# A change to a kernel

A Trainium2 kernel in raw Bass. Each change is traced through the code before it is run; then its result is given, and at the end why.

## The inputs

From the reference program:

~~~python
kernel_name = 'mk_xattn_seq_d4_seqx_r8_3c2079'
~~~

The reference program's inputs, by name, type and shape:

~~~text
x: float32 [8, 128, 256]
ctx_2048: float32 [8, 128, 256]
mask_Bx1xSxS2_ff0: float32 [8, 1, 128, 128]
mask_1x1xSxS2_fc1: float32 [1, 1, 128, 128]
mask_Bx1xSxS2_ff1: float32 [8, 1, 128, 128]
L0_xattn_Wqkv0: float32 [3072, 128]
L0_xattn_Wqkv1: float32 [3072, 128]
L0_xattn_Winj0: float32 [3072, 128]
L0_xattn_Winj1: float32 [3072, 128]
L0_xattn_Wo: float32 [128, 1024]
L0_xattn_bo: float32 [128]
L0_xattn_r_w_bias: float32 [16, 64]
L1_xattn_Wq: float32 [256, 256]
L1_xattn_bq: float32 [256]
L1_xattn_Wk: float32 [256, 64]
L1_xattn_bk: float32 [64]
L1_xattn_Wv: float32 [256, 64]
L1_xattn_bv: float32 [64]
L1_xattn_Wo: float32 [256, 256]
L1_xattn_bo: float32 [256]
L1_xattn_gamma: float32 [256]
L1_xattn_beta: float32 [256]
L2_xattn_ln1_scale: float32 [256]
L2_xattn_ln1_offset: float32 [256]
L2_xattn_wq1: float32 [256, 2048]
L2_xattn_bq1: float32 [2048]
L2_xattn_wk1: float32 [256, 2048]
L2_xattn_bk1: float32 [2048]
L2_xattn_wv1: float32 [256, 2048]
L2_xattn_bv1: float32 [2048]
L2_xattn_wo1: float32 [2048, 256]
L2_xattn_bo1: float32 [256]
L2_xattn_bias_k1: float32 [1, 1, 16, 128]
L2_xattn_bias_v1: float32 [1, 1, 16, 128]
L2_xattn_ln2_scale: float32 [256]
L2_xattn_ln2_offset: float32 [256]
L2_xattn_wq2: float32 [256, 2048]
L2_xattn_bq2: float32 [2048]
L2_xattn_wk2: float32 [256, 2048]
L2_xattn_bk2: float32 [2048]
L2_xattn_wv2: float32 [256, 2048]
L2_xattn_bv2: float32 [2048]
L2_xattn_wo2: float32 [2048, 256]
L2_xattn_bo2: float32 [256]
L2_xattn_bias_k2: float32 [1, 1, 16, 128]
L2_xattn_bias_v2: float32 [1, 1, 16, 128]
L2_xattn_ln_mlp_scale: float32 [256]
L2_xattn_ln_mlp_offset: float32 [256]
L2_xattn_w_fc1: float32 [256, 1024]
L2_xattn_b_fc1: float32 [1024]
L2_xattn_w_fc2: float32 [1024, 256]
L2_xattn_b_fc2: float32 [256]
L3_xattn_ln1_s: float32 [256]
L3_xattn_ln1_b: float32 [256]
L3_xattn_w_qkv: float32 [256, 768]
L3_xattn_b_qkv: float32 [768]
L3_xattn_w_ao: float32 [256, 256]
L3_xattn_b_ao: float32 [256]
L3_xattn_ln2_s: float32 [256]
L3_xattn_ln2_b: float32 [256]
L3_xattn_w_q: float32 [256, 256]
L3_xattn_b_q: float32 [256]
L3_xattn_w_kv: float32 [256, 512]
L3_xattn_b_kv: float32 [512]
L3_xattn_w_co: float32 [256, 256]
L3_xattn_b_co: float32 [256]
L3_xattn_ln3_s: float32 [256]
L3_xattn_ln3_b: float32 [256]
L3_xattn_w1: float32 [256, 1024]
L3_xattn_b1: float32 [1024]
L3_xattn_w2: float32 [1024, 256]
L3_xattn_b2: float32 [256]
~~~

## The kernel

This version passes the check below. Parts that the changes do not touch are left out, as marked.

~~~python
from contextlib import ExitStack
import numpy as np
import concourse.bass as bass
from concourse import mybir
F32 = mybir.dt.float32
F32R = mybir.dt.float32r
ALU = mybir.AluOpType
ACT = mybir.ActivationFunctionType
AX = mybir.AxisListType
P = 128
B = 8
D = 256
KC = D // P
T = B * P
NPAIR = 8
# ... lines 16 to 28 left out
class Shared:
    def __init__(self, nc, ctx, ins):
        self.nc, self.ctx, self.ins = nc, ctx, ins
        self.shared = {}
        def sb(name, shape, dtype=F32):
            return ctx.enter_context(nc.sbuf_tensor(name, shape, dtype))
        def alias(parts, size, name, shape):
            with ExitStack() as inner:
                out = [inner.enter_context(nc.sbuf_tensor(n, dims, F32)) for n, dims in parts]
            out.append(sb(name, shape, F32R))
            if size > int(np.prod(shape[1:])):
# ... lines 40 to 50 stand in the diff
        self.wS = sb("split_pair_weights", [P, 2, 3 * KC * D], F32R)
        self.x = sb("x_residual", [P, B, D])
        self.hT = sb("hT", [P, KC, T])
        self.cT = sb("ctxT", [P, KC, T])
        self.v = sb("v", [P, B, D])
        self.E = sb("probs", [P, 4, 1024])
        self.PT = sb("probsT", [P, 2, 1024])
        self.cx = sb("ctx_small", [P, 2, D])
        self.hn = sb("normalised", [P, 4, D])
        self.wA = sb("weights_a", [P, 2048])
        self.wB = sb("weights_b", [P, 2 * D + 2])
        self.w1 = sb("w_fc1", [P, KC, 1024])
        self.rows = sb("bias_rows", [P, len(ROWS), D])
        self.mask = sb("mask", [P, B, P])
        self.amask = sb("additive_mask", [P, B, P])
        self.st = sb("stats", [P, 256])
        self.cols = sb("bias_cols", [P, NCOLS])
        self.eps = sb("eps", [P, 2])
        self.consts = sb("consts", [P, 128 + 128 + 16 + 8])
        self.ident = self.consts[:, 0:128]
        self.mean_mat = self.consts[:, 128:256]
# ... lines 72 to 78 stand in the diff
        return self.rows[:, ROWS.index(name), :]
    def col(self, name):
        at, n = COLS[name]
        return self.cols[:, at:at + n]
    def counts(self, kind, **totals):
# ... lines 84 to 91 left out
    def sem(self, name):
        return self.ctx.enter_context(self.nc.semaphore(name))
# ... lines 94 to 101 left out
class Ring:
    def __init__(self, kinds, depth):
        self.kinds, self.depth = kinds, depth
    def before(self, n, i):
        m = n - self.depth
        if m < 0:
            if isinstance(i, int) and i == 0:
                return None
            m, i = m + len(self.kinds), i - 1
        kind = self.kinds[m]
        return kind, i * self.kinds.count(kind) + self.kinds[:m + 1].count(kind)
PAIRS = [(0, 0), (0, 1), (1, 0)]
PARTS = [(c, *pair) for c in range(KC) for pair in PAIRS]
class Layer0:
    SCALE = 64 ** -0.5
    QK = [(q, half, chunk) for q in range(2) for half in range(2) for chunk in range(2)]
    PACK = 12 * P + 1
    def __init__(self, g):
        self.g = g
        s = g.sem
        self.z_loaded = s("l0_z_loaded")
        self.u_loaded = s("l0_u_loaded")
        self.consts_loaded = s("l0_consts_loaded")
# ... lines 125 to 131 stand in the diff
        self.src_lo = s("l0_inputs_low_ready")
        self.w_hi = s("l0_weights_high_ready")
        self.w_lo = s("l0_weights_low_ready")
        self.qk_hi = s("l0_q_k_high_ready")
        self.qk_lo = s("l0_q_k_low_ready")
        self.v_full = s("l0_values_in_bank")
        self.v_ready = s("l0_values_ready")
        self.t_full = s("l0_t_bank_full")
        self.pt0 = s("l0_probsT_half0_ready")
        self.pt1 = s("l0_probsT_half1_ready")
        self.c_full = s("l0_c_bank_full")
        self.ctx = s("l0_ctx_ready")
        self.acc_done = s("l0_acc_units_done")
        self.nmax = s("l0_negmax_ready")
        self.rec = s("l0_recip_ready")
        self.norm0 = s("l0_probs_half0_normalised")
        self.norm1 = s("l0_probs_half1_normalised")
# ... lines 149 to 152 left out
        self.f_var = s("l0_var_ready")
        self.f_sd = s("l0_std_ready")
        self.f_rs = s("l0_rstd_ready")
        self.x_done = s("l0_output_ready")
        self.z = g.x[:, :, :]
# ... lines 158 to 164 stand in the diff
        self.ws = [g.wS[:, k, 0:8 * P].rearrange("p (q m o) -> p q m o", q=2, m=4) for k in range(2)]
        self.rwb = g.wA[:, 12 * P:12 * P + 1]
        self.wo = g.wB[:, 0:P]
        self.E = g.E[:, :, :].rearrange("p n (i h l) -> p n i h l", i=2, h=2)
        self.PT = g.PT[:, :, :].rearrange("p n (j h l) -> p n j h l", j=2, h=2)
        self.st = g.st[:, 0:64].rearrange("p (k n i h) -> p k n i h", k=4, n=4, i=2)
        self.bo = g.col("l0_bo")
        self.eps = g.eps[:, 0:1]
    def load_inputs(self, e):
        g, ins = self.g, self.g.ins
        e.dma_start(g.wA[:, 0:self.PACK], ins["l0_w"][0]).then_inc(self.w_loaded, 16)
        e.dma_start(self.z, ins["x_dbl"].rearrange("p (b l) -> p b l", b=B)).then_inc(self.z_loaded, 16)
        e.dma_start(self.u, ins["ctx_dbl"].rearrange("p (b l) -> p b l", b=B)).then_inc(self.u_loaded, 16)
        e.dma_start(g.consts[:, :], ins["consts"]).then_inc(self.consts_loaded, 16)
# ... lines 179 to 181 left out
        e.dma_start(g.rows[:, :, :].rearrange("p r n -> p (r n)"),
                    ins["rows"].broadcast_to([P, len(ROWS) * D])).then_inc(self.rest_loaded, 16)
    def sp(self, e):
        g, ins = self.g, self.g.ins
        def pair(p):
            e.wait_ge(self.v_ready, 8 * p)
            e.wait_ge(self.qk_lo, 8 * p)
            e.dma_start(g.wA[:, 0:self.PACK], self.at(ins["l0_w"], p)).then_inc(self.w_loaded, 16)
            e.wait_ge(self.acc_done, 8 * p)
            e.dma_start(self.wo, self.at(ins["l0_wo"], p)).then_inc(self.wo_loaded, 16)
        with e.Fori(1, NPAIR) as p:
            pair(p)
    @staticmethod
    def at(array, p):
# ... lines 196 to 213 stand in the diff
                for i, (m, kw, ks) in enumerate(PARTS):
                    mm = e.matmul(bank[n % 2][:, :], self.ws[kw][:, q, 2 * chunk + m, :],
                                  self.zu[m][ks][:, bs, ls], start=i == 0, stop=i == len(PARTS) - 1)
                mm.then_inc(self.s_full, 1)
        def project_v(b, p):
            if b >= 2:
                e.wait_ge(self.v_ready, 8 * p + b - 1)
            elif not (isinstance(p, int) and p == 0):
                e.wait_ge((self.pt1, self.ctx)[b], 8 * p)
            for j in range(2):
                for m, src in enumerate((self.z, self.u)):
                    mm = e.matmul((g.pT, g.pC)[b % 2][:, j * P:j * P + P], src[:, b, j * P:j * P + P],
# ... lines 226 to 237 stand in the diff
                e.wait_ge(self.norm0, 8 * p + u + 1)
                e.wait_ge(self.norm1, 8 * p + u + 1)
                if u == 0:
                    e.wait_ge(self.v_ready, 8 * p + 7)
                if not (isinstance(p, int) and p == 0 and u == 0):
                    e.wait_ge(self.pt1, 8 * p + u)
            else:
                e.wait_ge(self.pt0, 8 * p + u + 1)
            for h in range(2):
                for it in range(2):
# ... lines 248 to 266 stand in the diff
                e.wait_ge(self.wo_loaded, 16 * (p + 1))
            e.matmul(g.acc[u // 2][:, (u % 2) * D:(u % 2) * D + D], self.wo, g.cx[:, u % 2, :],
                     start=first and u % 2 == 0, stop=True, skip_group_check=True)\
                .then_inc(self.acc_done, 1)
        def steps(slots, p, first):
            for s in slots:
                for it in range(2):
                    if s < B:
                        scores(s, it, p)
                    if s < 2:
# ... lines 277 to 284 stand in the diff
            e.wait_ge(sem, 16)
        for b in range(4):
# ... lines 287 to 293 stand in the diff
                steps([B + t], p - 1, first)
                project_qk(p, [2 * t, 2 * t + 1])
            for b in range(4):
                project_v(b, p)
            steps(range(B), p, False)
# ... lines 299 to 316 left out
    def act(self, e):
        g = self.g
        bank = g.pS
        def high_sources():
            for half in range(2):
                for m, src in enumerate((self.z, self.u)):
                    if half == 0:
                        e.wait_ge((self.z_loaded, self.u_loaded)[m], 16)
                    for b in (4 * half, 4 * half + 2):
                        e.activation(self.zu[m][0][:, b:b + 2, :], src[:, b:b + 2, :], ACT.Copy)\
                            .then_inc(self.src_hi, 1)
        def high_weights(k):
            ws = slice(4 * P * k, 4 * P * (k + 1))
            e.activation(g.wS[:, 0, ws], g.wA[:, ws], ACT.Copy).then_inc(self.w_hi, 1)
        def high_qk(p, groups=range(8)):
            for n in groups:
                q, half, chunk = self.QK[n]
                e.wait_ge(self.s_full, 24 * p + n + 1)
                src = bank[n % 2][:, :].rearrange("p (b l) -> p b l", b=4)
                bs, ls = slice(4 * half, 4 * half + 4), slice(chunk * P, chunk * P + P)
# ... lines 337 to 348 stand in the diff
            e.wait_ge(self.s_full, 24 * p + 8 + 2 * u + it + 1)
            if not isinstance(p, int) or p > 0 or u >= 4:
# ... lines 351 to 357 stand in the diff
        def evacuate_t(u, p):
            e.wait_ge(self.t_full, 16 * p + 2 * u + 2)
            e.activation(self.PT[:, u % 2, 1, :, :], g.pT[:, :].rearrange("p (h l) -> p h l", h=2),
                         ACT.Copy).then_inc(self.pt1, 1)
        def steps(slots, p, more):
            for s in slots:
                if s < B:
                    exps(s, 0, p)
                if 0 <= s - 2 < B:
                    evacuate_t(s - 2, p)
                if s < B:
                    exps(s, 1, p)
# ... lines 370 to 388 left out
        for c in range(4):
            e.wait_ge(self.f_xc, c + 1)
            e.activation(g.sm[:, c, :], self.xs(c), ACT.Square).then_inc(self.f_sq, 1)
# ... lines 392 to 394 left out
        self.std(e, 3)
    def std(self, e, c):
        e.wait_ge(self.f_var, c + 1)
        e.activation(self.g.E[:, c, 0:512], self.var_bank(c)[:, :], ACT.Sqrt, bias=self.eps)\
            .then_inc(self.f_sd, 1)
    def dve(self, e):
        g = self.g
# ... lines 402 to 409 stand in the diff
            e.reciprocal(self.st[:, 3, u % 4, it, :], self.st[:, 2, u % 4, it, :])\
                .then_inc(self.rec, 1)
        def normalise(u, p):
            e.wait_ge(self.rec, 16 * p + 2 * u + 2)
            for h in range(2):
                i = e.tensor_scalar(self.E[:, u % 4, 1, h, :], self.E[:, u % 4, 1, h, :],
                                    self.st[:, 3, u % 4, 1, h:h + 1], None, ALU.mult)
            i.then_inc(self.norm1, 1)
        def evacuate_t(u, p):
            e.wait_ge(self.t_full, 16 * p + 2 * u + 1)
            e.tensor_copy(self.PT[:, u % 2, 0, :, :], g.pT[:, :].rearrange("p (h l) -> p h l", h=2))\
                .then_inc(self.pt0, 1)
        def evacuate_c(u, p):
            e.wait_ge(self.c_full, 8 * p + u + 1)
            if not (isinstance(p, int) and p == 0 and u < 2):
                e.wait_ge(self.acc_done, 8 * p + u - 1)
            e.tensor_copy(g.cx[:, u % 2, :], g.pC[:, 0:D]).then_inc(self.ctx, 1)
        def evacuate_v(b, p):
            e.wait_ge(self.v_full, 8 * p + b + 1)
            e.tensor_copy(g.v[:, b, :], (g.pT, g.pC)[b % 2][:, 0:D]).then_inc(self.v_ready, 1)
        def steps(slots, p):
            for s in slots:
                if s < B:
                    maxes(s, 0, p)
                if 0 <= s - 2 < B:
                    evacuate_t(s - 2, p)
                if 0 <= s - 1 < B:
                    reciprocals(s - 1, 1, p)
# ... lines 438 to 440 left out
                if s < B:
                    reciprocals(s, 0, p)
                    maxes(s, 1, p)
                if s < 2:
                    evacuate_v(5 + 2 * s, p)
                if 0 <= s - 3 < B:
                    evacuate_c(s - 3, p)
# ... lines 448 to 455 stand in the diff
                    i = e.scalar_tensor_tensor(out=self.q[1][:, bs, ls], in0=src, scalar=self.rwb,
# ... lines 457 to 470 stand in the diff
                evacuate_v(b, p)
            steps(range(B), p)
        n = 0
        for half in range(2):
            for m, src in enumerate((self.z, self.u)):
                for b in (4 * half, 4 * half + 2):
                    e.wait_ge(self.src_hi, n + 1)
                    e.tensor_tensor(self.zu[m][1][:, b:b + 2, :], src[:, b:b + 2, :],
                                    self.zu[m][0][:, b:b + 2, :].bitcast(F32), ALU.subtract)\
# ... lines 480 to 496 left out
        for c in range(4):
            e.wait_ge(self.f_mean, c + 1)
            e.tensor_tensor(self.xs(c), self.xs(c), g.acc[c][:, :], ALU.subtract)\
                .then_inc(self.f_xc, 1)
        for c in range(4):
            e.wait_ge(self.f_sd, c + 1)
            e.reciprocal(g.PT[:, c % 2, 0:512], g.E[:, c, 0:512]).then_inc(self.f_rs, 1)
            e.wait_ge(self.f_rs, c + 1)
            e.wait_ge(self.f_sq, c + 1)
            e.tensor_tensor(self.xs(c), self.xs(c), g.PT[:, c % 2, 0:512], ALU.mult)\
                .then_inc(self.x_done, 2)
            if c >= 1:
                e.wait_ge(self.x_done, 2 * c)
    def pool(self, e):
        g = self.g
        def low_weights(k):
# ... lines 513 to 534 stand in the diff
                e.tensor_tensor(self.E[:, u % 4, 0, :, :], self.E[:, u % 4, 0, :, :],
                                self.st[:, 3, u % 4, 0, :].unsqueeze(2).broadcast_to([P, 2, D]),
                                ALU.mult).then_inc(self.norm0, 1)
                if more and u >= 4:
                    e.wait_ge(self.w_hi, 2 * p + 3 + (u - 4) // 2)
                    low_weights(u - 4)
# ... lines 541 to 552 left out
def row_rstd(s, e, k):
    two = slice(2 * k, 2 * k + 2)
    wait(e, s.aggr, 2 * k + 2)
    e.tensor_scalar(s.ve[:, two], s.mv[:, two, 1], s.eps, None, ALU.add).then_inc(s.veps.sem, 1)
# ... lines 557 to 559 left out
class NormT:
    def __init__(self, g, name, dst, x_ready, prev, norm=None, split=False):
        self.g, self.dst, self.x_ready, self.prev, self.norm = g, dst, x_ready, prev, norm
# ... lines 563 to 572 left out
        self.eps = 1e-5
# ... lines 574 to 606 left out
    def pe(self, e):
        g = self.g
        for sem, value in self.prev:
            wait(e, sem, value)
        for b in range(B):
# ... lines 612 to 617 left out
            for c in range(KC):
                src = g.hn[:, b % 4, c * P:c * P + P] if self.norm else g.x[:, b, c * P:c * P + P]
                mm = e.transpose(self.banks[b % 2][:, c * P:c * P + P], src, g.ident)
            mm.then_inc(self.t_full.sem, 1)
    def act(self, e):
        g = self.g
        for b in range(B):
            wait(e, self.t_full, b + 1)
            bank = self.banks[b % 2]
            if self.norm:
                scale, offset = self.norm
# ... lines 629 to 639 left out
    def high(self, e, b):
        wait(e, self.done, b + 1)
        ts = slice(b * P, b * P + P)
        e.activation(self.g.split[:, 1, 0, :, ts], self.dst[:, :, ts], ACT.Copy).then_inc(self.hi.sem, 1)
# ... lines 644 to 647 left out
class SplitContext:
# ... lines 649 to 654 left out
    def act(self, e):
        g = self.g
        for sem, value in self.free:
            wait(e, sem, value)
        for c in range(KC):
            for half in range(2):
                ts = slice(half * HALF, half * HALF + HALF)
                e.activation(g.split[:, 0, 0, c, ts], g.cT[:, c, ts], ACT.Copy).then_inc(self.hi, 1)
    def dve(self, e):
        g = self.g
        for c in range(KC):
            for half in range(2):
                ts = slice(half * HALF, half * HALF + HALF)
                e.wait_ge(self.hi, 2 * c + half + 1)
                e.tensor_tensor(g.split[:, 0, 1, c, ts], g.cT[:, c, ts],
                                g.split[:, 0, 0, c, ts].bitcast(F32), ALU.subtract).then_inc(self.lo, 1)
    def drained(self):
        return [(self.lo, 4)]
class Project:
# ... lines 674 to 676 left out
        self.srcs, self.ws, self.bs = (kv_src, q_src), (wk, wq), (bk, bq)
        self.kv_src, self.wv, self.bv, self.groups = kv_src, wv, bv, groups
# ... lines 679 to 686 left out
    def project(self, e, which):
        n = 4 * which
        for half in range(2):
# ... lines 690 to 692 left out
            for m in range(2):
                if n >= 4:
                    wait(e, self.qk, n - 3)
                for c in range(KC):
                    mm = e.matmul(self.banks[n % 4][:, :], self.ws[which][:, c, m * P:m * P + P],
                                  self.srcs[which][:, c, half * HALF:half * HALF + HALF],
                                  start=c == 0, stop=c == KC - 1)
                mm.then_inc(self.full.sem, 1)
                n += 1
    def pe(self, e):
        for sem, value in self.half_prev + self.w_loaded:
# ... lines 704 to 708 left out
        for b in range(B):
# ... lines 710 to 713 left out
            for c in range(KC):
                mm = e.matmul(self.banks[b % 4][:, 0:width], self.kv_src[:, c, b * P:b * P + P],
                              self.wv[:, c, :], start=c == 0, stop=c == KC - 1)
            mm.then_inc(self.full.sem, 1)
    def evacuate(self, e, which):
        n, dst = 4 * which, (self.kT, self.qT)[which]
        for half in range(2):
            for m in range(2):
                wait(e, self.full, n + 1)
                e.activation(dst[:, m, half * HALF:half * HALF + HALF], self.banks[n % 4][:, :],
                             ACT.Identity, bias=self.bs[which][:, m:m + 1]).then_inc(self.qk.sem, 1)
# ... lines 725 to 739 left out
        for sem, value in self.prev:
# ... lines 741 to 746 left out
class SmallHeads:
    def __init__(self, g, name, project, hd, scale, multiply, masks_ready):
        self.g, self.hd, self.scale, self.multiply = g, hd, scale, multiply
        self.keys_ready = [(project.qk, 4)]
        self.q_ready = [(project.qk, 8)]
        self.v_ready = [(project.vs, B), (project.ones, 2)]
# ... lines 753 to 769 left out
        self.km = g.km[:, :, :].rearrange("p n (j t) -> p n j t", j=4)
        self.sm = g.sm[:, :, :].rearrange("p n (j t) -> p n j t", j=4)
        self.E = g.E[:, :, 0:512].rearrange("p n (j t) -> p n j t", j=4)
        self.PT = g.PT[:, :, 0:512].rearrange("p n (j t) -> p n j t", j=4)
# ... lines 774 to 783 left out
    def pool(self, e):
        for sem, value in self.keys_ready:
            wait(e, sem, value)
        for n in range(self.N + 2):
# ... lines 788 to 790 left out
            if n < self.N:
                b, _, m, h = self.unit(n)
                if n >= 3:
                    wait(e, self.s_full, n - 2)
                e.tensor_tensor(self.km[:, n % 3], self.kT[:, m, b * P:b * P + P].unsqueeze(1)
                                .broadcast_to([P, 4, P]),
                                self.heads[:, h:h + 4].unsqueeze(2).broadcast_to([P, 4, P]),
                                ALU.mult).then_inc(self.keys.sem, 1)
# ... lines 799 to 810 left out
    def pe(self, e):
        g = self.g
        for sem, value in self.q_ready:
            wait(e, sem, value)
        for s in range(self.N + 4):
            if s < self.N:
# ... lines 817 to 821 left out
                e.matmul(self.bS[n % 2][:, :], self.qT[:, m, b * P:b * P + P], self.km[:, n % 3],
                         start=True, stop=True).then_inc(self.s_full.sem, 1)
            n = s - 3
            if 0 <= n < self.N:
# ... lines 826 to 828 left out
                for j in range(4):
                    mm = e.transpose(self.bT[n % 2][:, j * P:j * P + P], self.E[:, n % 4, j, :],
                                     g.ident)
                mm.then_inc(self.t_full.sem, 1)
            n = s - 4
            if 0 <= n < self.N:
                b, gr, _, _ = self.unit(n)
                if n == 0:
                    for sem, value in self.v_ready:
# ... lines 838 to 841 left out
                for j in range(4):
                    mm = e.matmul(self.bC[n % 2][:, j * P:j * P + P], self.PT[:, n % 2, j, :],
                                  self.vx[:, b, 0 if self.hd == 8 else gr, :], start=True, stop=True)
                mm.then_inc(self.c_full.sem, 1)
    def act(self, e):
        for s in range(self.N + 2):
            n = s - 2
            if n >= 0:
                wait(e, self.t_full, n + 1)
                e.activation(self.PT[:, n % 2], self.bT[n % 2][:, :]
                             .rearrange("p (j t) -> p j t", j=4), ACT.Copy).then_inc(self.pt.sem, 1)
            n = s
            if n < self.N:
# ... lines 855 to 857 left out
                for j in range(4):
                    i = e.activation(self.E[:, n % 4, j, :], self.sm[:, n % 4, j, :], ACT.Exp,
                                     bias=self.mn[:, n % 4, j:j + 1], scale=-1.0)
                i.then_inc(self.exp.sem, 1)
    def dve(self, e):
        g, hd = self.g, self.hd
        for sem, value in self.masks_ready:
            wait(e, sem, value)
        for s in range(self.N + 5):
            n = s
            if n < self.N:
                b = self.unit(n)[0]
                wait(e, self.s_full, n + 1)
# ... lines 871 to 883 left out
            if n >= 0:
                b, gr, _, _ = self.unit(n)
                bank = self.bC[n % 2]
                wait(e, self.c_full, n + 1)
# ... lines 888 to 892 left out
                src = bass.AP(tensor=bank, offset=first, ap=[[512, P], [step, 4], [1, hd]])
                e.tensor_tensor(g.v[:, b, 4 * hd * gr:4 * hd * (gr + 1)]
                                .rearrange("p (j d) -> p j d", j=4), src,
                                self.rc[:, n % 4, :].unsqueeze(2).broadcast_to([P, 4, hd]),
                                ALU.mult).then_inc(self.done.sem, 1)
    def drained(self):
        return [(self.done, self.N), (self.pt, self.N)]
class OutProject:
# ... lines 901 to 917 left out
    def pe(self, e):
        g = self.g
        for sem, value in self.prev + self.w_loaded:
            wait(e, sem, value)
        for s in range(B + 1):
            if s < B:
# ... lines 924 to 926 left out
                for c in range(KC):
                    mm = e.transpose(self.bT[b % 2][:, c * P:c * P + P], g.v[:, b, c * P:c * P + P],
                                     g.ident)
                mm.then_inc(self.t_full.sem, 1)
            b = s - 1
            if b >= 0:
# ... lines 933 to 935 left out
                for c in range(KC):
                    mm = e.matmul(self.bO[b % 2][:, 0:D], g.cx[:, b % 2, c * P:c * P + P],
                                  self.wo[:, c, :], start=c == 0, stop=c == KC - 1)
                mm.then_inc(self.o_full.sem, 1)
    def act(self, e):
        g = self.g
        for b in range(B):
# ... lines 943 to 945 left out
            e.activation(g.cx[:, b % 2, :], self.bT[b % 2][:, 0:D], ACT.Copy).then_inc(self.cx.sem, 1)
# ... lines 947 to 955 left out
class NormRows:
    def __init__(self, g, name, x_ready, eps, gamma, beta):
        self.g, self.x_ready, self.eps, self.gamma, self.beta = g, x_ready, eps, gamma, beta
# ... lines 959 to 968 left out
    def dve(self, e):
        g = self.g
        for k in range(GROUPS + 1):
            if k < GROUPS:
                row_stats(self, e, k)
                for b in (2 * k, 2 * k + 1):
                    wait(e, self.aggr, b + 1)
                    e.scalar_tensor_tensor(out=g.x[:, b, :], in0=g.x[:, b, :],
                                           scalar=self.mv[:, b, 0:1], in1=self.gamma,
                                           op0=ALU.subtract, op1=ALU.mult).then_inc(self.scaled.sem, 1)
            if k >= 1:
                wait(e, self.rstd, k)
                for b in (2 * k - 2, 2 * k - 1):
                    wait(e, self.scaled, b + 1)
                    e.scalar_tensor_tensor(out=g.x[:, b, :], in0=g.x[:, b, :],
                                           scalar=self.rs[:, b:b + 1], in1=self.beta,
                                           op0=ALU.mult, op1=ALU.add).then_inc(self.x.sem, 1)
# ... lines 986 to 988 left out
class Mlp:
# ... lines 990 to 999 left out
    def load(self, e):
        g = self.g
        for sem, value in self.w_free:
            wait(e, sem, value)
        e.dma_start(g.w1[:, :, :], g.ins[self.ins_names[0]]).then_inc(self.w_loaded.sem, 16)
        e.dma_start(g.w2[:, :, :], g.ins[self.ins_names[1]]).then_inc(self.w_loaded.sem, 16)
# ... lines 1006 to 1010 left out
    def pe(self, e):
# ... lines 1012 to 1014 left out
        for half in range(2):
            for sem, value in (self.half_prev, self.prev)[half]:
                wait(e, sem, value)
            for f in range(8):
                if n >= 4:
                    wait(e, self.gelu, n - 3)
                for c in range(KC):
                    mm = e.matmul(g.acc[n % 4][:, :], g.w1[:, c, f * P:f * P + P],
                                  g.hT[:, c, half * HALF:half * HALF + HALF],
                                  start=c == 0, stop=c == KC - 1)
                mm.then_inc(self.f_full.sem, 1)
                n += 1
        for b in range(B):
# ... lines 1028 to 1030 left out
            for f in range(8):
                mm = e.matmul(self.bO[b % 4][:, 0:D], self.gT[:, f, b * P:b * P + P], g.w2[:, f, :],
                              start=f == 0, stop=f == 7)
            mm.then_inc(self.o_full.sem, 1)
    def act(self, e):
        n = 0
        for half in range(2):
            for f in range(8):
                wait(e, self.f_full, n + 1)
                e.activation(self.gT[:, f, half * HALF:half * HALF + HALF], self.g.acc[n % 4][:, :],
                             self.func, bias=self.b1[:, f:f + 1]).then_inc(self.gelu.sem, 1)
# ... lines 1042 to 1051 left out
class CrossAttention:
    SCALE = 128 ** -0.5
# ... lines 1054 to 1070 left out
        self.bias = g.wA[:, 3 * KC * D:self.PACK]
# ... lines 1072 to 1075 left out
        self.E = g.E[:, :, 0:2 * (P + 1)].rearrange("p n (h t) -> p n h t", h=2)
        self.PT = g.PT[:, :, 0:D].rearrange("p n (h t) -> p n h t", h=2)
        self.st = g.st[:, 192:224].rearrange("p (k n h) -> p k n h", k=4, n=4)
        self.qb = g.st[:, 224:226]
        self.ring = Ring(["act"] * 16, 2)
    def sp(self, e):
        at = Layer0.at
        w, rows, wo = self.sources()
        with e.Fori(1, NPAIR) as p:
            wait(e, self.v_ready, 8 * p)
# ... lines 1086 to 1090 left out
    def load_first(self, e):
        w, rows, wo = self.sources()
        for sem, value in self.w_free:
            wait(e, sem, value)
        self.load_w(e, w[0:1].rearrange("a p n -> (a p) n"), rows[0:1])
        for sem, value in self.wo_free:
# ... lines 1097 to 1103 left out
    def project(self, e, which, p=0):
        g = self.g
        if which == 0:
            wait(e, self.w_lo, 2 * p + 1)
        n = 4 * which
        for half in range(2):
# ... lines 1110 to 1112 left out
            for h in range(2):
                self.claim(e, n, p)
                for i, (c, kw, ks) in enumerate(PARTS):
                    mm = e.matmul(g.pS[n % 2][:, :], self.w[:, kw, 1 - which, c, h * P:h * P + P],
                                  g.split[:, which, ks, c, half * HALF:half * HALF + HALF],
                                  start=i == 0, stop=i == len(PARTS) - 1)
                mm.then_inc(self.s_full.sem, 1)
                n += 1
    def claim(self, e, n, p):
        need = self.ring.before(n, p)
        if need is not None:
            wait(e, self.s_free, need[1])
    def evacuate(self, e, which, p=0):
        n = 4 * which
        for half in range(2):
            for h in range(2):
                wait(e, self.s_full, 16 * p + n + 1)
                bank = self.g.pS[n % 2]
# ... lines 1131 to 1139 left out
                i.then_inc(self.s_free.sem, 1)
# ... lines 1141 to 1143 left out
    def pe(self, e):
        g = self.g
        bank = g.pS
        def project_v(b, p):
            if b >= 2:
                wait(e, self.v_ready, 8 * p + b - 1)
            elif not (isinstance(p, int) and p == 0):
                wait(e, (self.pt, self.ctx)[b], 8 * p)
            if b == 0:
                wait(e, self.w_lo, 2 * p + 2)
            for i, (c, kw, ks) in enumerate(PARTS):
                mm = e.matmul((g.pT, g.pC)[b % 2][:, 0:D], g.split[:, 0, ks, c, b * P:b * P + P],
                              self.w[:, kw, 2, c, :], start=i == 0, stop=i == len(PARTS) - 1)
            mm.then_inc(self.v_full.sem, 1)
        def scores(u, p):
            self.claim(e, 8 + u, p)
            if u == 0:
                wait(e, self.s_free, 16 * p + 8)
                wait(e, self.bk, 2 * p + 2)
            for h in range(2):
                mm = e.matmul(bank[u % 2][:, h * (P + 1):(h + 1) * (P + 1)],
                              self.qT[:, h, u * P:u * P + P], self.kT[:, h, u, :],
                              start=True, stop=True)
            mm.then_inc(self.s_full.sem, 1)
        def transposes(u, p):
            wait(e, self.norm, 8 * p + u + 1)
            if u == 0:
                wait(e, self.v_ready, 8 * p + 7)
            if not (isinstance(p, int) and p == 0 and u == 0):
                wait(e, self.pt, 8 * p + u)
            for h in range(2):
                mm = e.transpose(g.pT[:, h * P:h * P + P], self.E[:, u % 4, h, 0:P], g.ident)
            mm.then_inc(self.t_full.sem, 1)
        def context(u, p):
            wait(e, self.pt, 8 * p + u + 1)
            if u == 0:
                wait(e, self.v_ready, 8 * p + 8)
            if not (isinstance(p, int) and p == 0 and u == 0):
                wait(e, self.ctx, 8 * p + u)
            for h in range(2):
                mm = e.matmul(g.pC[:, h * P:h * P + P], g.v[:, u, h * P:h * P + P],
                              self.PT[:, u % 2, h, :], start=True, stop=True)
            mm.then_inc(self.c_full.sem, 1)
        def output(u, p, first):
            wait(e, self.ctx, 8 * p + u + 1)
            if u == 0:
                wait(e, self.wo_loaded, 16 * (p + 1))
            for h in range(2):
                mm = e.matmul(g.acc[u // 2][:, (u % 2) * D:(u % 2) * D + D],
# ... lines 1193 to 1195 left out
            mm.then_inc(self.acc_done.sem, 1)
# ... lines 1197 to 1225 left out
    def act(self, e):
        g = self.g
        bank = g.pS
        def exps(u, p):
            wait(e, self.nmax, 8 * p + u + 1)
            if not isinstance(p, int) or p > 0 or u >= 4:
                wait(e, self.t_full, 8 * p + u - 3)
                wait(e, self.norm, 8 * p + u - 3)
            for h in range(2):
                i = e.activation(self.E[:, u % 4, h, :], bank[u % 2][:, h * (P + 1):(h + 1) * (P + 1)],
                                 ACT.Exp, bias=self.st[:, 1, u % 4, h:h + 1],
                                 accum_out=self.st[:, 2, u % 4, h:h + 1])
            i.then_inc(self.s_free.sem, 1)
        def evacuate_t(u, p):
            wait(e, self.t_full, 8 * p + u + 1)
            e.activation(self.PT[:, u % 2], g.pT[:, 0:D].rearrange("p (h t) -> p h t", h=2),
                         ACT.Copy).then_inc(self.pt.sem, 1)
# ... lines 1243 to 1257 left out
    def dve(self, e):
        g = self.g
        bank = g.pS
        bias_v = self.bias_v.unsqueeze(2).broadcast_to([P, 2, P])
        def evacuate_v(b, p):
# ... lines 1263 to 1266 left out
            e.tensor_tensor(g.v[:, b, :], (g.pT, g.pC)[b % 2][:, 0:D], g.bv[:, 0, :], ALU.add)\
                .then_inc(self.v_ready.sem, 1)
        def maxes(u, p):
            wait(e, self.s_full, 16 * p + 8 + u + 1)
            e.tensor_reduce(self.st[:, 1, u % 4, :], bank[u % 2][:, 0:2 * (P + 1)]
                            .rearrange("p (h t) -> p h t", h=2), AX.X, ALU.max, negate=True)\
                .then_inc(self.nmax.sem, 1)
        def normalise(u, p):
            wait(e, self.s_free, 16 * p + 8 + u + 1)
# ... lines 1276 to 1324 left out
        for sem, value in self.prev:
# ... lines 1326 to 1333 left out
    def high(self, e, start, end):
# ... lines 1335 to 1399 left out
        for sem, value in self.free:
            wait(e, sem, value)
        for dst, src in self.loads:
# ... lines 1403 to 1413 left out
        for sem, value in self.loaded + self.free:
# ... lines 1415 to 1513 left out
        for sem, value in self.prev:
# ... lines 1515 to 1547 left out
def layout(a):
# ... lines 1549 to 1566 left out
    w, wo, rows = [], [], []
    for i in "12":
# ... lines 1569 to 1571 left out
        bias = np.stack([n(k).reshape(NPAIR, 2, P) for k in ("bq", "bk", "bias_k")])
# ... lines 1573 to 1589 left out
    rows = {"l1_bv": np.concatenate([f["L1_xattn_bv"], np.zeros(D - 64, np.float32)]),
# ... lines 1591 to 1599 left out
        np.eye(P, dtype=np.float32), np.full((P, P), 1.0 / P, np.float32),
# ... lines 1601 to 1613 left out
~~~

## The check

Each version is built for the chip and then run in the instruction-level simulator with its race detector on. The run must end, and the outputs must be finite and agree with the reference within bounds. A version can fail by a data race, a semaphore race, a deadlock, NaN or inf, wrong values, a read of memory that it has not written, or a refusal by the build. The simulator fills memory that was never written with NaN and refuses most reads of bytes that still belong to an earlier tile.

## Change 1, to the kernel above

~~~diff
--- before.py
+++ after.py
@@ -40,11 +40,11 @@
                 sb(name + "_rest", [P, size - int(np.prod(shape[1:]))])
             return out
         self.big, self.split = alias([("big", [P, 8192])], 8192, "split_sources", [P, 2, 2, KC, T])
-        self.w2, self.wC, self.kz_hi = alias([("w_fc2", [P, 8, D]), ("weights_c", [P, 2048])], 4096,
-                                             "l0_keys_high", [P, 4096])
-        self.sm, self.km, self.bv, self.kz_lo = alias(
-            [("masked_scores", [P, 4, 512]), ("masked_keys", [P, 3, 512]),
-             ("value_bias_rows", [P, 2, D])], 4096, "l0_keys_low", [P, 4096])
+        self.w2, self.wC, self.k_parts = alias([("w_fc2", [P, 8, D]), ("weights_c", [P, 2048])], 4096,
+                                               "l0_keys_parts", [P, 2, 2 * T])
+        self.sm = sb("masked_scores", [P, 4, 512])
+        self.km = sb("masked_keys", [P, 3, 512])
+        self.bv = sb("value_bias_rows", [P, 2, D])
         self.qT, self.kT, self.q_parts = alias(
             [("qT", [P, 2 * T]), ("kT", [P, 2 * B * (P + 1)])], 2 * T + 2 * B * (P + 1),
             "l0_queries_parts", [P, 2, 2 * T])
@@ -72,7 +72,8 @@
         self.head8 = self.consts[:, 256:272]
         self.head16 = self.consts[:, 272:280]
         self.acc = [ctx.enter_context(nc.psum_tensor(f"acc{i}", [P, 512], F32)) for i in range(4)]
-        self.pS = [ctx.enter_context(nc.psum_tensor(f"pS{i}", [P, 512], F32)) for i in range(2)]
+        self.scores = ctx.enter_context(nc.psum_tensor("pS", [P, 2, 512], F32))
+        self.pS = [self.scores[:, i, :] for i in range(2)]
         self.pT = ctx.enter_context(nc.psum_tensor("pT", [P, 512], F32))
         self.pC = ctx.enter_context(nc.psum_tensor("pC", [P, 512], F32))
     def row(self, name):
@@ -125,7 +126,7 @@
         self.rest_loaded = s("l0_biases_and_context_loaded")
         self.w_loaded = s("l0_pair_weights_loaded")
         self.wo_loaded = s("l0_wo_loaded")
-        self.consts_set = s("l0_key_zeros_set")
+        self.consts_set = s("l0_eps_set")
         self.s_full = s("l0_s_bank_full")
         self.s_free = s("l0_s_bank_free_by_act")
         self.src_hi = s("l0_inputs_high_ready")
@@ -158,7 +159,8 @@
         self.u = g.hT[:, :, :].rearrange("p c t -> p (c t)").rearrange("p (b l) -> p b l", b=B)
         flat = [[g.split[:, m, k, :, :].rearrange("p c t -> p (c t)") for k in range(2)] for m in range(2)]
         self.zu = [[a.rearrange("p (b l) -> p b l", b=B) for a in parts] for parts in flat]
-        self.kz = [a[:, :].rearrange("p (b h l) -> p b h l", b=B, h=2) for a in (g.kz_hi, g.kz_lo)]
+        self.k = [g.k_parts[:, k, :].rearrange("p (b l) -> p b l", b=B) for k in range(2)]
+        self.S = g.scores[:, :, :].rearrange("p h (i l) -> p h i l", i=2)
         self.q = [g.q_parts[:, k, :].rearrange("p (b l) -> p b l", b=B) for k in range(2)]
         self.v = g.v[:, :, :].rearrange("p b (j n) -> p b j n", j=2)
         self.w = g.wA[:, 0:12 * P].rearrange("p (q m o) -> p q m o", q=3, m=4)
@@ -196,18 +198,16 @@
         return array[bass.ds(p, 1)].rearrange("a p n -> (a p) n")
     def pe(self, e):
         g = self.g
-        ring = Ring(["dve"] * 8 + ["act"] * 16, 2)
         bank = g.pS
-        def claim(n, p):
-            need = ring.before(n, p)
-            if need is not None:
-                e.wait_ge({"dve": self.qk_lo, "act": self.s_free}[need[0]], need[1])
         def project_qk(p, groups=range(8)):
             if groups[0] == 0:
                 e.wait_ge(self.w_lo, 4 * (p + 1))
             for n in groups:
                 q, half, chunk = self.QK[n]
-                claim(n, p)
+                if n >= 2:
+                    e.wait_ge(self.qk_lo, 8 * p + n - 1)
+                elif not (isinstance(p, int) and p == 0):
+                    e.wait_ge(self.s_free, 16 * p)
                 if isinstance(p, int) and p == 0 and n < 3:
                     e.wait_ge(self.src_lo, 4 if n < 2 else 8)
                 bs, ls = slice(4 * half, 4 * half + 4), slice(chunk * P, chunk * P + P)
@@ -226,12 +226,15 @@
                                   self.w[:, 2, 2 * j + m, :], start=m == 0, stop=m == 1)
             mm.then_inc(self.v_full, 1)
         def scores(u, it, p):
-            claim(8 + 2 * u + it, p)
-            if (u, it) == (0, 0):
+            if u == 0:
                 e.wait_ge(self.qk_lo, 8 * p + 8)
+            else:
+                e.wait_ge(self.s_free, 16 * p + 2 * u + it - 1)
             for i, (kq, kk) in enumerate(PAIRS):
-                mm = e.matmul(bank[it][:, :], self.q[kq][:, u, it * P:it * P + P],
-                              self.kz[kk][:, u, :, :], start=i == 0, stop=i == len(PAIRS) - 1)
+                for h in range(2):
+                    rows = slice(64 * h, 64 * h + 64)
+                    mm = e.matmul(self.S[:, h, it, :], self.q[kq][rows, u, it * P:it * P + P],
+                                  self.k[kk][rows, u, :], start=i == 0, stop=i == len(PAIRS) - 1)
             mm.then_inc(self.s_full, 1)
         def transposes(u, jt, p):
             if jt == 0:
@@ -248,19 +251,18 @@
                     mm = e.transpose(g.pT[:, (2 * h + it) * P:(2 * h + it + 1) * P],
                                      self.E[:, u % 4, it, h, jt * P:jt * P + P], g.ident)
             mm.then_inc(self.t_full, 1)
-        def context(u, h, p):
-            if h == 0:
-                if u == 0:
-                    e.wait_ge(self.v_ready, 8 * p + 8)
-                e.wait_ge(self.pt0, 8 * p + u + 1)
-                e.wait_ge(self.pt1, 8 * p + u + 1)
-                if not (isinstance(p, int) and p == 0 and u == 0):
-                    e.wait_ge(self.ctx, 8 * p + u)
+        def context(u, p):
+            if u == 0:
+                e.wait_ge(self.v_ready, 8 * p + 8)
+            e.wait_ge(self.pt0, 8 * p + u + 1)
+            e.wait_ge(self.pt1, 8 * p + u + 1)
+            if not (isinstance(p, int) and p == 0 and u == 0):
+                e.wait_ge(self.ctx, 8 * p + u)
             for j in range(2):
-                mm = e.matmul(g.pC[64 * h:64 * h + 64, 0:D], self.v[:, u, j, 64 * h:64 * h + 64],
-                              self.PT[:, u % 2, j, h, :], start=j == 0, stop=j == 1)
-            if h == 1:
-                mm.then_inc(self.c_full, 1)
+                for h in range(2):
+                    mm = e.matmul(g.pC[64 * h:64 * h + 64, 0:D], self.v[:, u, j, 64 * h:64 * h + 64],
+                                  self.PT[:, u % 2, j, h, :], start=j == 0, stop=j == 1)
+            mm.then_inc(self.c_full, 1)
         def output(u, p, first):
             e.wait_ge(self.ctx, 8 * p + u + 1)
             if u == 0:
@@ -277,8 +279,8 @@
                         project_v(4 + 2 * s + it, p)
                     if 0 <= s - 2 < B:
                         transposes(s - 2, it, p)
-                    if 0 <= s - 3 < B:
-                        context(s - 3, it, p)
+                    if it == 0 and 0 <= s - 3 < B:
+                        context(s - 3, p)
                 if 0 <= s - 4 < B:
                     output(s - 4, p, first)
         for sem in (self.w_loaded, self.z_loaded, self.u_loaded):
@@ -287,7 +289,6 @@
             project_v(b, 0)
         project_qk(0)
         e.wait_ge(self.consts_loaded, 16)
-        e.wait_ge(self.consts_set, 6)
         steps(range(B), 0, True)
         def pair(p, first):
             for t in range(4):
@@ -337,12 +338,7 @@
                 if q == 0:
                     i = e.activation(self.q[0][:, bs, ls], src, ACT.Identity, bias=self.rwb)
                 else:
-                    for h in range(2):
-                        rows = slice(64 * h, 64 * h + 64)
-                        i = e.activation(self.kz[0][rows, bs, h, ls], src[rows], ACT.Copy,
-                                         scale=self.SCALE)
-                        if h == 0:
-                            i.then_inc(self.qk_hi, 1)
+                    i = e.activation(self.k[0][:, bs, ls], src, ACT.Copy, scale=self.SCALE)
                 i.then_inc(self.qk_hi, 1)
         def exps(u, it, p):
             e.wait_ge(self.nmax, 16 * p + 2 * u + it + 1)
@@ -351,7 +347,7 @@
                 e.wait_ge(self.t_full, 16 * p + 2 * (u - 4) + 2)
                 e.wait_ge((self.norm0, self.norm1)[it], 8 * p + u - 3)
             for h in range(2):
-                i = e.activation(self.E[:, u % 4, it, h, :], bank[it][:, h * D:h * D + D], ACT.Exp,
+                i = e.activation(self.E[:, u % 4, it, h, :], self.S[:, h, it, :], ACT.Exp,
                                  bias=self.st[:, 1, u % 4, it, h:h + 1],
                                  accum_out=self.st[:, 2, u % 4, it, h:h + 1])
             i.then_inc(self.s_free, 1)
@@ -402,8 +398,7 @@
         bank = g.pS
         def maxes(u, it, p):
             e.wait_ge(self.s_full, 24 * p + 8 + 2 * u + it + 1)
-            e.tensor_reduce(self.st[:, 1, u % 4, it, :],
-                            bank[it][:, :].rearrange("p (h l) -> p h l", h=2), AX.X, ALU.max,
+            e.tensor_reduce(self.st[:, 1, u % 4, it, :], self.S[:, :, it, :], AX.X, ALU.max,
                             negate=True).then_inc(self.nmax, 1)
         def reciprocals(u, it, p):
             e.wait_ge(self.s_free, 16 * p + 2 * u + it + 1)
@@ -448,8 +443,7 @@
         def low_qk(p, groups=range(8)):
             for n in groups:
                 q, half, chunk = self.QK[n]
-                high = 12 * p + (n if q == 0 else 4 + 2 * (n - 4))
-                e.wait_ge(self.qk_hi, high + 1)
+                e.wait_ge(self.qk_hi, 8 * p + n + 1)
                 src = bank[n % 2][:, :].rearrange("p (b l) -> p b l", b=4)
                 bs, ls = slice(4 * half, 4 * half + 4), slice(chunk * P, chunk * P + P)
                 if q == 0:
@@ -457,14 +451,9 @@
                                                in1=self.q[0][:, bs, ls].bitcast(F32),
                                                op0=ALU.add, op1=ALU.subtract)
                 else:
-                    for h in range(2):
-                        rows = slice(64 * h, 64 * h + 64)
-                        if h == 1:
-                            e.wait_ge(self.qk_hi, high + 2)
-                        i = e.scalar_tensor_tensor(out=self.kz[1][rows, bs, h, ls], in0=src[rows],
-                                                   scalar=self.SCALE,
-                                                   in1=self.kz[0][rows, bs, h, ls].bitcast(F32),
-                                                   op0=ALU.mult, op1=ALU.subtract)
+                    i = e.scalar_tensor_tensor(out=self.k[1][:, bs, ls], in0=src, scalar=self.SCALE,
+                                               in1=self.k[0][:, bs, ls].bitcast(F32),
+                                               op0=ALU.mult, op1=ALU.subtract)
                 i.then_inc(self.qk_lo, 1)
         def pair(p):
             for b in range(4):
@@ -513,22 +502,11 @@
             ws = slice(2 * P * k, 2 * P * (k + 1))
             e.tensor_tensor(g.wS[:, 1, ws], g.wA[:, ws], g.wS[:, 0, ws].bitcast(F32), ALU.subtract)\
                 .then_inc(self.w_lo, 1)
-        def zeros(a, h):
-            return a[64 - 64 * h:128 - 64 * h, :, h, :].bitcast(F32)
-        for n, (dst, value) in enumerate(((self.eps, 1e-5), (g.eps[:, 1:2], -0.5),
-                                          (zeros(self.kz[0], 0), 0.0), (zeros(self.kz[0], 1), 0.0))):
-            if n:
-                e.wait_ge(self.consts_set, n)
-            e.memset(dst, value).then_inc(self.consts_set, 1)
-        e.wait_ge(self.consts_set, 4)
+        e.memset(self.eps, 1e-5).then_inc(self.consts_set, 1)
+        e.memset(g.eps[:, 1:2], -0.5).then_inc(self.consts_set, 1)
         for k in range(4):
             e.wait_ge(self.w_hi, k // 2 + 1)
             low_weights(k)
-        e.wait_ge(self.w_lo, 4)
-        e.memset(zeros(self.kz[1], 0), 0.0).then_inc(self.consts_set, 1)
-        e.wait_ge(self.consts_set, 5)
-        e.memset(zeros(self.kz[1], 1), 0.0).then_inc(self.consts_set, 1)
-        e.wait_ge(self.consts_set, 6)
         def pair(p, more):
             for u in range(B):
                 e.wait_ge(self.rec, 16 * p + 2 * u + 1)
~~~

### Trace

1. Hunks in order.
 - Allocation: `kz_hi`/`kz_lo` go; `k_parts` [P, 2, 2*T] lies over `w2`/`wC`; `sm`, `km`, `bv` become plain tensors.
 - PSUM: `pS0`, `pS1` become one tensor `pS` [P, 2, 512]; `g.pS[i]` is now a view.
 - `consts_set` is renamed. `self.k` replaces `self.kz`; `self.S` views the scores as p h i l.
 - `pe`: the `claim` ring becomes explicit waits on `qk_lo` and `s_free`; `scores` writes `self.S[:, h, it, :]` with 64-row operands; `context` does both heads at once; the wait for `consts_set` 6 goes.
 - `act`: `high_qk` writes full-height keys with one increment; `exps` reads `self.S[:, h, it, :]`.
 - `dve`: `maxes` reads `self.S[:, :, it, :]`; `low_qk` waits on `8 * p + n + 1` and writes `self.k[1]`.
 - `pool`: the zero memsets go; two eps memsets remain.

2. Space. `k_parts` is 2 * 2048 fp32 = 4096 words, 16 KiB, equal to `w2` (2048 words) plus `wC` (2048). `sm` 2048 + `km` 1536 + `bv` 512 = 4096 words, the size the `kz_lo` alias had. SBUF does not grow. PSUM: `acc` 4 banks, `pS` 4 KiB = 2 banks, `pT` 1, `pC` 1, total 8. It fits.

3. Are the new key bytes written before they are read? `self.k[0]` is [P, 8, 256]. `high_qk` for q = 1 runs n = 4..7 over half and chunk, so it covers b 0..7 and l 0..255 on all partitions. `low_qk` covers `self.k[1]` likewise. `scores` at u = 0 waits `qk_lo >= 8p + 8`, met after the last low part, and each low part waits for its high part. The zero halves are no longer needed, because the contraction takes rows 64h..64h+63 of both operands. The operands agree in start partition (0 or 64), so nothing unwritten is read here.

4. `qk_hi` count. Formerly it was 4 + 8 = 12 per pair; now 8. `low_qk` waits 8p + n + 1: n = 0 gives 1, n = 7 gives 8, and p = 1, n = 0 gives 9. This agrees with one `then_inc` per n.

5. `consts_set` now reaches 2. The removed waits are 1..6 in `pool` and 6 in `pe`. Whether a left-out line still waits for more cannot be seen. The two memsets touch different columns, so they need no order between them.

6. `project_qk` waits. n = 0, 1 at p >= 1 wait `s_free >= 16p`, so every exp of the previous pair is done, and each exp followed its max through `nmax`. n = 2 waits `qk_lo >= 8p + 1`: the low part of n = 0 has left bank 0. n = 7 waits 8p + 6, the low part of n = 5. Within this phase bank n % 2 has one user at a time, since `low_qk` follows `high_qk`. Closed.

7. `context`. Head h writes partitions 64h..64h+63 of `pC`, now j outer and h inner. Two groups are open at once in one bank, but in different quadrants. The Trainium skill's PSUM page says groups in different quadrants of one bank are independent, and `start` clears bits only in the quadrants written. The column tiles differ and the row tile is the full 128, so no two row tiles share the bank. Fine.

8. Row tiles in `scores`. h = 0 uses rows 0..63, h = 1 rows 64..127: different row tiles, which may run together. `self.S[:, h, ...]` is the h-th 2 KiB of `pS`, so h = 0 writes bank 0 and h = 1 writes bank 1. Two row tiles do not meet in a bank. The increment sits on the last matmul (h = 1, i = 2), and matmuls complete in program order, so `s_full` covers both heads.

9. What does `it` select now? `rearrange("p h (i l) -> p h i l", i=2)` gives columns 256*it..256*it+255 of the bank. So (u, 0) and (u, 1) lie in the same two banks, in different column halves. Before the change `bank[it]` put them in different banks. Question: do the waits keep engines apart per bank, or only per half?

10. First trip, p = 0. `scores(0, 0)` waits `qk_lo >= 8`, writes columns 0..255 of banks 0 and 1, and increments `s_full` to 9. `scores(0, 1)` takes the same `if u == 0` branch, waits again for `qk_lo >= 8`, already met, and starts on columns 256..511 of both banks. Between them PE has only `project_v(4, 0)` (s = 0, it = 0). Meanwhile `maxes(0, 0)` on DVE waits `s_full >= 24*0 + 8 + 0 + 0 + 1 = 9` and then reads `self.S[:, :, 0, :]`, both banks, all partitions. No wait orders this read with the matmuls of `scores(0, 1)`. `project_v(4, 0)` waits `v_ready >= 3`, which says nothing about `maxes(0, 0)`.

11. Middle trip, u = 3, it = 1, p = 0. PE waits `s_free >= 0 + 6 + 1 - 1 = 6`, so exps of units 0..5 are finished, the last being (2, 1). Unit (3, 0) is unit 6: its max and exps may still be reading columns 0..255 of both banks while PE writes columns 256..511. The distance of two was right for one bank per `it`; here it only protects the bytes of a half. Last, u = 7, it = 1: the wait is 14, and unit 14 is unprotected in the same way.

12. ACT against DVE. `exps(u, 0)` waits `nmax` for unit (u, 0) only; `maxes(u, 1)` waits `s_full` only. ACT can read half 0 while DVE reads half 1 of the same banks. In `steps` on DVE, `reciprocals(s, 0, p)` stands before `maxes(s, 1, p)` and waits `s_free >= 16p + 2u + 1`, so that pair is in fact held apart. For the other order, `exps(u, 1)` against `maxes(u + 1, 0)`: the latter waits `s_full` of unit 2u + 2, which PE issues after `s_free >= 2u + 1`, that is, before `exps(u, 1)` has finished. In DVE order `reciprocals(u, 1)` comes after `maxes(u + 1, 0)`, so this overlap is open as well.

13. Does a different address excuse it? The PSUM page says two engines on one bank × quadrant at once collide even on disjoint columns, reads against reads included, and that guarding must be by bank × quadrant, not by address. All 128 partitions are used on every side, so the quadrants coincide. The suspicion of step 9 stands.

14. Accumulation bits. `start` of (0, 1) clears bits of the whole bank, but the group of (0, 0) has ended by then in issue order, and data are kept. The sums stay right.

15. Other users of `g.pS`: `CrossAttention` slices `bank[u % 2][:, ...]`, legal on a view. `bass.AP(tensor=bank, ...)` in `SmallHeads` takes a `bC` defined in left-out lines; no guess is made. `tensor_reduce` over [P, 2, 256] with AX.X gives [P, 2], a fitting output shape.

16. Weighing. Semaphore counts, values and space hold on the printed lines. The fault is unordered access to banks 0 and 1 by PE and DVE, first at `scores(0, 1)` against `maxes(0, 0)`, and again by PE against ACT and ACT against DVE. It repeats for every unit. The forecast is a failure by PSUM bank conflict; the remaining chance of passing is that the detector compares bytes only.

Verdict before the run: it fails with a data race (chance of passing: 18 in 100).

### Result

The version failed with a data race.

~~~text
PsumBankConflict: PSUM bank conflict (core 0): DVE READ(pS) and the earlier PE WRITE(pS) both use PSUM bank 4, partitions 0-31, and nothing orders them: the earlier instruction is PE instruction #79 and engine DVE is only synchronized with PE instructions through #70.
Prior Instruction I-279 :  PE Matmult out=[dt.float32@pS_set+256:[[1024, 128], [1, 256]]] in=[dt.float32r@l0_keys_parts_set:[[4096, 64], [1, 256]], dt.float32r@l0_queries_parts_set+2176:[[4096, 64], [1, 128]]] start_tensor_calc=False stop_tensor_calc=True tile_size=(64, 128) tile_position=(0, 0) 
Current Instruction I-8017 : DVE TensorReduce wait:S[l0_s_bank_full]>=9 out=[dt.float32@stats_set+16:[[256, 128], [1, 2]]] in=[dt.float32@pS_set:[[1024, 128], [512, 2], [1, 256]]] op=AluOpType.max axis=AxisListType.X negate=True  update:S[l0_negmax_ready]++1
~~~

## Trying a fix

Step 10 found it: bank 4 is head 0's bank of `pS`; PE #79, writing at `pS_set+256`, belongs to `scores(0, 1)`, and the DVE reduce with `s_full` >= 9 is `maxes(0, 0)`. Each unit must wait for every earlier unit's exps, which also closes steps 11 and 12.

~~~diff
--- before.py
+++ after.py
@@ -227,8 +227,8 @@
             mm.then_inc(self.v_full, 1)
         def scores(u, it, p):
-            if u == 0:
+            if (u, it) == (0, 0):
                 e.wait_ge(self.qk_lo, 8 * p + 8)
             else:
-                e.wait_ge(self.s_free, 16 * p + 2 * u + it - 1)
+                e.wait_ge(self.s_free, 16 * p + 2 * u + it)
             for i, (kq, kk) in enumerate(PAIRS):
                 for h in range(2):
~~~

Before unit 2u + it, exactly 2u + it exps of the pair are finished, each after its max, so both banks are idle; the next max follows the new matmuls. For deadlock, `scores(s, 1)` needs `exps(s, 0)`, which stands before `evacuate_t(s - 2, p)` on ACT, and `maxes(s, 0)` opens the DVE slot: no cycle on printed lines. Unseen waits on `consts_set` and the interleaved groups in `context` remain risks. Chance of passing: 83 in 100.

The patched version passed the check.

The run confirms that the stronger `s_free` wait, which `scores(0, 1)` now takes in place of the `qk_lo` wait, ends the conflict and that the `context` and `consts_set` risks did not bite; the patched version was not run on a chip. It is a cure and keeps the change. It gives up the overlap of one half's score matmuls with the other half's max and exps. "Each unit must wait" is too strong: both halves of one u could be written under one wait and announced together. After the patch the printed lines show no other unordered pair of engines on these two banks.

## Why change 1 failed

The rule that decides, from the PSUM page of the Trainium skill, is ordering by bank × quadrant; disjoint columns do not excuse a pair. Before the change `bank[it]` gave each half its own bank, and `claim`, two units back, waited for that bank's last exps or, at `u = 0`, for its last low part. The page measured TensorE write against VectorE read as `PSUM_COLLISION`, with mostly wrong data for the reader, so on a chip the read of `maxes(0, 0)` could come back wrong where the two overlap in time.

The trace in hindsight. Steps 9, 10 and 13 decided it: `it` as a column half, no wait between `scores(0, 1)` and `maxes(0, 0)`, and guarding by bank.

The PE-against-ACT overlap of step 11 and the ACT-against-DVE one of step 12 follow from the printed waits, but the failing run stopped before it reported either. The patched version has neither: PE writes a half, and `maxes` reads it, only after the `exps` of every earlier half have ended.

The result settles step 16's doubt whether the detector compares bytes only: it does not. The pass settles what steps 5 and 15 left open: no left-out wait on `consts_set` hangs the run, and the `bC` access pattern builds and runs.

To carry over. When a change moves the double-buffer index of a PSUM tile from the bank to a column range, recheck every reuse wait, and every pair of readers on different engines, per bank and quadrant, since waits two units back then protect only the bytes of one half.
